# A change to a kernel

A Trainium2 kernel in raw Bass. Each change is traced through the code before it is run; then its result is given, and at the end why.

## The inputs

From the reference program:

~~~python
kernel_name = 'mk_adaln_attn_ffn_d1_seqx_r8_91f478'
~~~

The reference program's inputs, by name, type and shape:

~~~text
x: float32 [128, 32, 512]
cond_128: float32 [128, 128]
fside_S_0: float32 [32]
L0_cond_weight: float32 [32, 8, 9]
L0_cond_c_weight: float32 [32, 128]
L0_attn_q_codes: int32 [512, 4096]
L0_attn_q_scales: float32 [4, 4096]
L0_attn_k_codes: int32 [512, 1024]
L0_attn_k_scales: float32 [4, 1024]
L0_attn_v_codes: int32 [512, 1024]
L0_attn_v_scales: float32 [4, 1024]
L0_attn_o_codes: int32 [4096, 512]
L0_attn_o_scales: float32 [32, 512]
L0_cond2_W0: float32 [128, 128]
L0_cond2_b0: float32 [128]
L0_cond2_W1: float32 [128, 128]
L0_cond2_b1: float32 [128]
L0_cond2_W2: float32 [128, 8]
L0_cond2_b2: float32 [8]
L0_cond2_weight: float32 [8, 32, 32, 1]
L0_cond2_bias_k: float32 [8, 32]
L0_ffn_base_W: float32 [512, 512]
L0_ffn_gate_W: float32 [28, 512]
L0_ffn_lora_A: float32 [28, 8, 512]
L0_ffn_lora_B: float32 [28, 512, 8]
~~~

## The kernel

This version passes the check below. Parts that the changes do not touch are left out, as marked.

~~~python
from contextlib import ExitStack
import concourse.bass as bass
from concourse import mybir
F32 = mybir.dt.float32
F16 = mybir.dt.float16
BF16 = mybir.dt.bfloat16
I32 = mybir.dt.int32
U32 = mybir.dt.uint32
ALU = mybir.AluOpType
ACT = mybir.ActivationFunctionType
AX = mybir.AxisListType
P = 128
B, S, D = 128, 32, 512
TOKENS = B * S
TILES = TOKENS // P
TB = P // S
KT = D // P
CHUNK = 512
CHUNKS = TOKENS // CHUNK
# ... lines 20 to 26 stand in the diff
LT = LB + TAPS - 1
XTILES = 8
WKV, WQ, WO = 2 * KT * HD, KT * RF * HD, RF * D
WCODES = WKV + WQ + WO
PIECE = 1024
PIECES = WCODES // PIECE
FSCALE = 64.0
TINY = 1e-12
SM_SCALE = float(HD) ** -0.5
EXPERTS, RANK, LORA = 28, 8, 2.0
ER = EXPERTS * RANK
EH = ER // 2
GL = EXPERTS + ER
COND_K = 8
PASSES = ((0, 0), (0, 1), (1, 0))
class Rows:
    def __init__(self, nc):
        def dram(name, shape, dt=F16):
            return nc.dram_tensor(name, shape, dt, kind="Internal").ap()
        self.aggb = dram("aggb_rows", [B, S], F32)
        self.aggw = dram("aggw_rows", [B, 2, S * S])
# ... lines 48 to 54 stand in the diff
        banks = ctx.enter_context(nc.psum_tensor("banks", [P, 8, 512], F32))
        bank = [banks[:, n] for n in range(8)]
        accT = ctx.enter_context(nc.sbuf_tensor("accT", [P, NT, TOKENS], F32))
        hT = ctx.enter_context(nc.sbuf_tensor("hT", [P, CHUNKS, KT, 2, CHUNK], F16))
# ... lines 59 to 62 left out
class HeadWeights:
    def __init__(self, nc, c):
        def sb(name, shape, dt=F32):
            return c.enter_context(nc.sbuf_tensor(name, shape, dt))
        def sem(name):
            return c.enter_context(nc.semaphore(name))
        self.kv = sb("w_kv", [P, 2, WKV], F16)
# ... lines 70 to 76 stand in the diff
        self.rope_k = sb("rope_k", [P, 2, 2, S])
        self.cos2 = sb("cos2", [P, S])
        self.sin2 = sb("sin2", [P, S])
        self.mask_b = sb("mask_b", [P, CT * RF, S], BF16)
        self.ident = sb("ident", [P, P])
# ... lines 82 to 96 stand in the diff
        self.wait_piece(pool, g, 0)
        pool.tensor_scalar(self.kv[:, g % 2], self.codes[:, 0], -8.0, 1.0, ALU.add, ALU.mult).then_inc(self.piece_done, 1)
    def make_qo(self, pool, g, j):
        self.wait_piece(pool, g, j)
        dst = self.q[:, g % 2, (j - 1) * PIECE:j * PIECE] if j < 3 else self.o[:, g % 2, (j - 3) * PIECE:(j - 2) * PIECE]
        return pool.tensor_scalar(dst, self.codes[:, j % 2], -8.0, 1.0, ALU.add, ALU.mult).then_inc(self.piece_done, 1)
    def make_rope(self, pool, g):
        last_q = self.scales[:, g, 0:RF, KT - 1:KT].broadcast_to([P, RF, S])
        last_k = self.scales[:, g, K_ROW, KT - 1:KT].broadcast_to([P, S])
        for which, t in enumerate((self.cos2, self.sin2)):
            pool.tensor_tensor(self.rope_q[:, g % 2, which], t[:].unsqueeze(1).broadcast_to([P, RF, S]), last_q, ALU.mult)
            ins = pool.tensor_tensor(self.rope_k[:, g % 2, which], t[:], last_k, ALU.mult)
        return ins
def prepare_and_convolve(nc, c, a, bank, accT, hT, w, rows):
    def sb(name, shape, dt=F32):
        return c.enter_context(nc.sbuf_tensor(name, shape, dt))
    def sem(name):
        return c.enter_context(nc.semaphore(name))
    def sems(name, n):
        return [sem(f"{name}{m}") for m in range(n)]
    UNITS = KT * CGROUPS
    BLOCKS = P // LB
    HALF = P // 2
    xT = accT[:].rearrange("p n t -> p (n t)").rearrange("p (k g j b) -> p k g j b", k=KT, g=CGROUPS, j=BLOCKS)
    band = sb("band", [P, CGROUPS, CG, LT])
    h_f = sb("h_f", [P, 2, CG, P])
# ... lines 123 to 132 stand in the diff
    att = sb("att", [P, COND_K])
    att_T = sb("att_T", [COND_K, B])
    stat = sb("stat", [P, 4])
    agg_sb = sb("agg_sb", [P, S * S + S])
# ... lines 137 to 146 stand in the diff
    params_loaded = sem("params_loaded")
    kern_loaded = sem("kern_loaded")
    ident_loaded = sem("ident_loaded")
    band_loaded = sem("band_loaded")
    x_loaded = [sems(f"x_loaded{k}", CGROUPS) for k in range(KT)]
# ... lines 152 to 167 left out
    f_loaded = sems("f_loaded", 2)
    f_hi = sem("f_hi")
# ... lines 170 to 179 stand in the diff
    hT_hi = sem("hT_hi")
    hT_ready = sem("hT_ready")
# ... lines 182 to 195 left out
    def _(sp):
# ... lines 197 to 209 left out
        for dst, src in ((w.scales, a["scales"]), (w.cos2, a["cos2"]), (w.sin2, a["sin2"]), (mask_f, a["mask"])):
# ... lines 211 to 219 left out
        def store_f(m):
            _, dst, parts, cols = f_pieces[m]
# ... lines 222 to 233 left out
            load_f(j)
        for m in range(PIECES - 2, len(f_pieces)):
# ... lines 236 to 245 stand in the diff
    def _(pe):
        def conv(n):
# ... lines 248 to 258 left out
            for j in range(4):
                lo, hi = max(LB * j - PAD, 0), min(LB * j - PAD + LT, HALF)
                m0 = lo - (LB * j - PAD)
                pe.matmul(out[:, :, lo:hi], xT[:, k, g, j0 + j], band[:, g, :, m0:m0 + hi - lo], start=j == 0, stop=False,
                          skip_group_check=True)
# ... lines 264 to 273 left out
        def turn(t):
            u, half = t // 2, t % 2
            if t == 0:
                pe.wait_ge(ident_loaded, 16)
            pe.wait_ge(h_added, 2 * u + 2)
            if t >= 3:
                pe.wait_ge(hT_ready, t - 2)
            for s in range(4):
                mm = pe.transpose(bank[3 + t % 3][:, s * P:(s + 1) * P], h_f[:, u % 2, 4 * half + s], w.ident[:])
            mm.then_inc(hT_psum, 1)
# ... lines 284 to 301 left out
        for n in range(2 * UNITS):
# ... lines 303 to 308 left out
            if n in (4, 5):
# ... lines 310 to 312 left out
                m = n - 4
                pe.matmul(bank[7 - m], att_T[:], kern[:, 512 * m:512 * (m + 1)], start=True, stop=True).then_inc(agg_psum, 1)
# ... lines 315 to 323 stand in the diff
    def _(dve):
        def add_ctx(n):
# ... lines 326 to 350 left out
        def tables(m):
# ... lines 352 to 361 left out
            elif m == 4:
                dve.wait_ge(scale_step, 2)
                dve.tensor_tensor(w.scales[:], w.scales[:], w.ratios[:], ALU.add).then_inc(scale_step, 1)
            elif m < 5 + NKV // 2:
                dve.wait_ge(scale_step, 3)
                heads = slice(2 * (m - 5), 2 * (m - 4))
                dve.reciprocal(recips[:, heads], w.scales[:, heads]).then_inc(scale_step, 1)
# ... lines 369 to 390 stand in the diff
            dve.scalar_tensor_tensor(out=agg_hl[:, 1, cols], in0=agg_sb[:, cols], scalar=FSCALE, in1=agg_hl[:, 0, cols],
                                     op0=ALU.mult, op1=ALU.subtract).then_inc(agg_low, 1)
        def f_lows(m):
            _, _, parts, cols = f_pieces[m]
# ... lines 395 to 402 left out
        for n in range(2 * UNITS):
# ... lines 404 to 409 left out
            if n in (5, 6):
                m = n - 5
                dve.wait_ge(agg_psum, m + 1)
                dve.tensor_copy(agg_sb[:, 512 * m:512 * (m + 1)], bank[7 - m]).then_inc(agg_done, 1)
            if n == 7:
                dve.wait_ge(agg_psum, 3)
# ... lines 416 to 426 stand in the diff
                f_lows((n - 13) // 2)
        for t in range(2 * UNITS - 3, 2 * UNITS):
# ... lines 429 to 431 left out
        for n, (bias, src) in enumerate(((b0, bank[7]), (b1, bank[6]))):
# ... lines 433 to 456 left out
def attention_and_ffn(nc, c, a, banks, accT, hT, w, rows, out):
    def sb(name, shape, dt=F32):
        return c.enter_context(nc.sbuf_tensor(name, shape, dt))
    def sem(name):
        return c.enter_context(nc.semaphore(name))
    def sems(name, n):
        return [sem(f"{name}{m}") for m in range(n)]
    STEPS = NKV * CHUNKS
    FIRST = (0, 0, 0)
# ... lines 466 to 475 stand in the diff
    stats = sb("stats", [P, 3, CT * RF])
    o_hl = sb("o_hl", [P, 2, RF, CHUNK], F16)
    w_ready = sem("w_ready")
    mixw_zeroed = sem("mixw_zeroed")
    q_psum = sems("q_psum", RF)
# ... lines 481 to 483 left out
    v_psum = sem("v_psum")
    v_scaled = sem("v_scaled")
    scores_psum = sem("scores_psum")
    mask_written = sem("mask_written")
    pv_psum = sems("pv_psum", TB)
    o_psum = sems("o_psum", NT)
    o_scaled = sems("o_scaled", NT)
    k_moved = sem("k_moved")
    k_cos_done = sem("k_cos_done")
    k_sin_done = sem("k_sin_done")
# ... lines 494 to 504 stand in the diff
    exp_done = sem("exp_done")
    sum_done = sem("sum_done")
    inv_done = sem("inv_done")
    probs = sem("probs")
# ... lines 509 to 519 left out
    aggb = hT[:, 4:6].rearrange("p c k a t -> p (c k a t)").bitcast(F32)
    x_f = hT[:, 6:8].rearrange("p c k a t -> p (c k a t)").bitcast(F32).rearrange("p (t d) -> p t d", d=D)
    x_hl = w.q[:, 0].rearrange("p (n h d) -> p n h d", n=2, h=2)
# ... lines 523 to 536 stand in the diff
    mixw_loaded = sem("mixw_loaded")
    aggb_loaded = sem("aggb_loaded")
    iota_loaded = sem("iota_loaded")
    x_loaded = sems("xt_loaded", XTILES)
# ... lines 541 to 562 left out
    s_bank, kv_bank = banks[:, 6], banks[:, 7]
# ... lines 564 to 576 left out
    def at(step):
        return step[0] * CHUNKS + step[1]
# ... lines 579 to 585 left out
    def table(t, parts=slice(0, P)):
# ... lines 587 to 589 left out
    def _(sp):
        def wait_chunk(ch):
# ... lines 592 to 594 left out
            sp.wait_ge(v_psum, KT * (STEPS - CHUNKS + ch + 1))
        x_rows = a["x"].rearrange("(t p) l -> t p l", p=P)
        out_rows = out.rearrange("(t p) l -> t p l", p=P)
        def load_x(t):
            sp.dma_start(tile_of(t), x_rows[t]).then_inc(x_loaded[t % XTILES], 16)
# ... lines 600 to 620 stand in the diff
            g, ch, _ = i
            if g < NKV - 1:
# ... lines 623 to 634 left out
            elif ch == 6:
                load_mixw(1)
                wait_chunk(5)
                sp.dma_start(aggb, rows.aggb.rearrange("b s -> (b s)").partition_broadcast(P)).then_inc(aggb_loaded, 16)
        def load_mixw(h):
# ... lines 640 to 659 stand in the diff
        wait_chunk(7)
        for t in range(XTILES // 2, XTILES):
            load_x(t)
        for t in range(TILES - 1):
            store(t)
# ... lines 665 to 672 left out
    def _(pe):
        def project_q(n, tile, kt):
            if kt:
                pe.wait_ge(q_scaled[tile], 3 * at(n) + kt)
# ... lines 677 to 685 stand in the diff
                mm = pe.matmul(banks[:, tile], w.q[:, n[2], kt * RF * HD + tile * HD:kt * RF * HD + (tile + 1) * HD],
                               hT[:, n[1], kt, hp], start=kt == 0 and hp == 0, stop=hp == 1, skip_group_check=True)
            mm.then_inc(q_psum[tile], 1)
        def project_k(n, kt):
            if kt:
                pe.wait_ge(k_scaled, 3 * at(n) + kt)
            else:
                if n[1] == 0 and n[0]:
                    pe.wait_ge(w_ready, n[0])
                if at(n):
                    pe.wait_ge(v_moved, at(n))
            for hp in range(2):
                mm = pe.matmul(kv_bank, w.kv[:, n[2], kt * HD:(kt + 1) * HD], hT[:, n[1], kt, hp],
                               start=kt == 0 and hp == 0, stop=hp == 1, skip_group_check=True)
            mm.then_inc(k_psum, 1)
        def project_v(n, kt):
            if kt:
# ... lines 703 to 717 stand in the diff
            if at(i) == 0:
                pe.matmul(s_bank, w.ident_b[:], w.mask_b[:].rearrange("p n s -> p (n s)"), start=True, stop=False,
                          skip_group_check=True)
            for j in range(CT):
                for b in range(TB):
                    t = j * P + b * S
                    mm = pe.matmul(s_bank[b * S:(b + 1) * S, j * P:(j + 1) * P], k_f[:, 0, t:t + S], q_f[:, :, t:t + S],
                                   start=False, stop=j == CT - 1, skip_group_check=True)
            mm.then_inc(scores_psum, 1)
        def values(p, blocks):
            if blocks[0] == 0:
                if at(p):
# ... lines 730 to 739 stand in the diff
            for j in range(CT):
                for m, (vp, pp) in enumerate(PASSES):
                    for b in blocks:
                        block_rows = slice(b * S, (b + 1) * S)
                        mm = pe.matmul(pv_bank(p, b)[:, j * P:(j + 1) * P], v_hl[block_rows, p[1] % 2, vp, j],
                                       pT_hl[block_rows, pp, j * P:(j + 1) * P], start=j == 0 and m == 0, stop=m == 2, skip_group_check=True)
                        if j == CT - 1 and m == 2:
                            mm.then_inc(pv_psum[b], 1)
        def output(p, tile, h):
            if h:
# ... lines 750 to 756 stand in the diff
            for op in range(2):
                mm = pe.matmul(o_bank(tile), w.o[:, p[2], h * D + tile * P:h * D + (tile + 1) * P], o_hl[:, op, h],
                               start=h == 0 and op == 0, stop=op == 1, skip_group_check=True)
            mm.then_inc(o_psum[tile], 1)
        def transpose_acc(t):
# ... lines 762 to 768 left out
            for k in range(KT):
                mm = pe.transpose(xT_bank[:, k * P:(k + 1) * P], accT[:, k, t * P:(t + 1) * P], w.ident[:])
# ... lines 771 to 829 left out
        def lora_transpose(t):
# ... lines 831 to 835 left out
            for h in range(2):
                mm = pe.transpose(loraT_bank[:, h * P:(h + 1) * P], lora[:, t % 2, h * EH:(h + 1) * EH], w.ident[:])
            mm.then_inc(loraT_psum, 1)
        def lora_out(t):
# ... lines 840 to 842 left out
            for h in range(2):
                for i, (lp, wp) in enumerate(PASSES):
                    mm = pe.matmul(base_bank(t), loraT[:, t % 2, lp, h], lb[:, wp, h], start=False,
                                   stop=h == 1 and i == 2, skip_group_check=True)
            mm.then_inc(ffn_psum, 1)
# ... lines 848 to 923 stand in the diff
        project_k(FIRST, 0)
        project_q(FIRST, 1, 0)
        project_q(FIRST, 0, 1)
# ... lines 927 to 935 left out
        project_q(FIRST, 3, 2)
        project_q(FIRST, 1, 3)
        project_k(FIRST, 3)
# ... lines 939 to 953 stand in the diff
        scores(LAST)
        output(PRIOR, 0, 2)
# ... lines 956 to 1025 left out
    @block.vector
    def _(dve):
# ... lines 1028 to 1039 stand in the diff
        def turn_cos(n, pair):
# ... lines 1041 to 1064 stand in the diff
        def write_mask(i):
            if at(i):
# ... lines 1067 to 1078 left out
        def softmax_T(i):
            dve.wait_ge(probs, at(i) + 1)
            if at(i):
                dve.wait_ge(p_ready, at(i))
            dve.transpose(pT[:], sc[:]).then_inc(probs_T, 1)
        def out_low(p, b):
            dve.wait_ge(out_hi[b], at(p) + 1)
            hi, lo = (o_hl[:, part].rearrange("p h (j b q) -> p b j h q", b=TB, q=S)[:, b] for part in range(2))
            dve.tensor_tensor(lo, pv_bank(p, b).rearrange("p (j h q) -> p j h q", h=RF, q=S), hi, ALU.subtract).then_inc(out_ready[b], 1)
# ... lines 1088 to 1148 left out
        def finish(t):
# ... lines 1150 to 1152 left out
            dve.scalar_tensor_tensor(out=res[:, t % 2], in0=base_bank(t), scalar=1 / FSCALE, in1=tile_of(t),
                                     op0=ALU.mult, op1=ALU.add).then_inc(res_done, 1)
        def body(n, i, p, r):
# ... lines 1156 to 1214 stand in the diff
        scores_T(LAST)
        softmax_max(LAST)
# ... lines 1217 to 1265 left out
        for c in range(2):
# ... lines 1267 to 1269 left out
            dve.scalar_tensor_tensor(out=res[:, t % 2, half(c)], in0=end_bank(c), scalar=1 / FSCALE, in1=tile_of(t)[:, half(c)],
                                     op0=ALU.mult, op1=ALU.add).then_inc(res_done, 1)
    @block.gpsimd
    def _(pool):
        def rotate_k_sin(n):
# ... lines 1275 to 1282 stand in the diff
            ins.then_inc(k_sin_done, 1)
        def rotate_k_cos(n):
            pool.wait_ge(k_sin_done, at(n) + 1)
            pool.tensor_tensor(by_s(k_f[:, 0]), by_s(k_f[:, 0]), table(w.rope_k[:, n[2], 0]), ALU.mult).then_inc(k_cos_done, 1)
        def add_k(n):
# ... lines 1288 to 1299 stand in the diff
                               ALU.subtract).then_inc(shifted, 1)
        def normalize(i):
            pool.wait_ge(inv_done, at(i) + 1)
            pool.tensor_tensor(by_s(sc[:]), by_s(sc[:]), stats[:, 2].unsqueeze(2).broadcast_to([P, CT * RF, S]),
# ... lines 1304 to 1322 stand in the diff
        def dequantize(i):
            g, ch, _ = i
            if g == NKV - 1:
                if ch in (3, 4):
                    for tile in range(RF):
                        pool.wait_ge(q_psum[tile], KT * at(i))
                    pool.wait_ge(k_psum, KT * at(i))
                    pool.wait_ge(v_psum, KT * at(i))
                    pool.memset(part[ch - 1].bitcast(F32), 0.0).then_inc(mixw_zeroed, 1)
                return
            if ch == 0:
                if g:
                    pool.wait_ge(v_psum, KT * CHUNKS * g)
                w.make_kv(pool, g + 1)
            elif 2 <= ch < 6:
                if ch == 2 and g:
                    for tile in range(RF):
                        pool.wait_ge(q_psum[tile], KT * CHUNKS * g)
                if ch == 4 and g:
                    for tile in range(NT):
                        pool.wait_ge(o_psum[tile], RF * CHUNKS * g)
                w.make_qo(pool, g + 1, ch - 1)
            elif ch == 6:
                w.make_rope(pool, g + 1).then_inc(w_ready, 1)
        def x_low(t):
            pool.wait_ge(xs_hi, t + 1)
            pool.tensor_tensor(x_hl[:, t % 2, 1], tile_of(t), x_hl[:, t % 2, 0], ALU.subtract).then_inc(xs_ready, 1)
        def y_low(t):
            pool.wait_ge(y_hi, t + 1)
            pool.tensor_tensor(y_hl[:, t % 2, 1], y_f[:, t % 2], y_hl[:, t % 2, 0], ALU.subtract).then_inc(y_ready, 1)
# ... lines 1353 to 1378 stand in the diff
        v_high(LAST)
        v_low(LAST)
        y_low(0)
        normalize(LAST)
        x_low(2)
        p_high(LAST)
# ... lines 1385 to 1392 left out
    def _(act):
# ... lines 1394 to 1399 stand in the diff
                act.wait_ge(scores_psum, at(n))
            act.activation(k_f[:, 0], kv_bank, ACT.Copy).then_inc(k_moved, 1)
        def scale_o(p, tile, h):
            act.wait_ge(o_psum[tile], RF * at(p) + h + 1)
            act.activation(o_bank(tile), o_bank(tile), ACT.Copy, scale=w.ratios[:, p[0], RF + tile, h:h + 1]).then_inc(o_scaled[tile], 1)
        def out_high(p, b):
            act.wait_ge(pv_psum[b], at(p) + 1)
            hi = o_hl[:, 0].rearrange("p h (j b q) -> p b j h q", b=TB, q=S)[:, b]
            act.activation(hi, pv_bank(p, b).rearrange("p (j h q) -> p j h q", h=RF, q=S), ACT.Copy).then_inc(out_hi[b], 1)
# ... lines 1409 to 1414 stand in the diff
        def y_high(t):
            act.wait_ge(y_added, t + 1)
            act.activation(y_hl[:, t % 2, 0], y_f[:, t % 2], ACT.Copy).then_inc(y_hi, 1)
# ... lines 1418 to 1420 left out
        def lora_high(t):
            act.wait_ge(loraT_psum, t + 1)
            act.activation(loraT[:, t % 2, 0], loraT_bank.rearrange("p (h t) -> p h t", h=2), ACT.Copy).then_inc(loraT_hi, 1)
# ... lines 1424 to 1466 stand in the diff
                scale_q(n, 2, 2)
            if p:
                scale_o(p, 2, 2)
# ... lines 1470 to 1475 stand in the diff
        scale_q(FIRST, 0, 1)
        scale_q(FIRST, 2, 0)
        scale_q(FIRST, 1, 1)
        scale_q(FIRST, 0, 2)
        scale_q(FIRST, 3, 1)
        scale_q(FIRST, 1, 2)
        scale_q(FIRST, 2, 1)
        scale_q(FIRST, 3, 2)
# ... lines 1484 to 1496 stand in the diff
        scale_o(PRIOR, 1, 2)
        x_high(1)
        exp(LAST)
# ... lines 1500 to 1545 left out
def kernel(**inputs):
# ... lines 1547 to 1550 left out
    def cols(codes, perm=None):
        n = codes.shape[1] // NKV
        return codes.reshape(KT, P, NKV, n).transpose(2, 1, 0, 3).reshape(NKV, P, KT * n)
    def split_dims(m, heads):
        return m.reshape(m.shape[0], heads, HD // 2, 2).transpose(0, 1, 3, 2).reshape(m.shape[0], -1)
    codes = np.concatenate([
        cols(split_dims(i["L0_attn_k_codes"], NKV)), cols(i["L0_attn_v_codes"]),
        cols(split_dims(i["L0_attn_q_codes"], 32)),
        i["L0_attn_o_codes"].reshape(NKV, RF, P, D).transpose(0, 2, 1, 3).reshape(NKV, P, RF * D)], axis=2)
# ... lines 1560 to 1566 stand in the diff
    band = np.zeros((CG, LB, CGROUPS, CG, LT), np.float32)
    taps = i["L0_cond_weight"].reshape(CGROUPS, CG, CG, TAPS).transpose(2, 0, 1, 3)
    for at in range(LB):
        band[:, at, :, :, at:at + TAPS] = taps[..., ::-1]
    t, s = np.arange(S)[:, None], np.arange(S)[None, :]
    arrays = {
        "x": i["x"].reshape(TOKENS, D),
        "xT": i["x"].reshape(B, CGROUPS, CG, KT, P // LB, LB).transpose(2, 5, 3, 1, 4, 0).reshape(P, KT, CGROUPS, P // LB, B),
        "band": band.reshape(P, CGROUPS, CG, LT),
        "params": np.concatenate([
# ... lines 1577 to 1584 stand in the diff
        "scales": scales,
        "base_T": i["L0_ffn_base_W"].T.reshape(KT, P, D).transpose(1, 0, 2),
# ... lines 1587 to 1593 left out
        "mask": np.tile(np.where(t > s, np.float32(-1e30), np.float32(0)), (TB, 1)),
# ... lines 1595 to 1603 left out
~~~

## The check

Each version is built for the chip and then run in the instruction-level simulator with its race detector on. The run must end, and the outputs must be finite and agree with the reference within bounds. A version can fail by a data race, a semaphore race, a deadlock, NaN or inf, wrong values, a read of memory that it has not written, or a refusal by the build. The simulator fills memory that was never written with NaN and refuses most reads of bytes that still belong to an earlier tile.

## Change 1, to the kernel above

~~~diff
--- before.py
+++ after.py
@@ -20,7 +20,7 @@
 CT = CHUNK // P
 NKV, RF, HD = 8, 4, 128
 NT = D // P
-ROWS, K_ROW = RF + NT + 1, RF + NT
+ROWS, K_ROW, V_ROW = RF + NT + 2, RF + NT, RF + NT + 1
 TAPS, PAD, CGROUPS = 9, 4, 4
 CG = S // CGROUPS
 LB = P // CG
@@ -48,7 +48,6 @@
         self.base = dram("base_rows", [P, 2, KT, D])
         self.gl = dram("gl_rows", [P, 2, KT, GL])
         self.lb = dram("lb_rows", [EH, 2, 2, D])
-        self.vt = dram("vt_rows", [NKV, KT * HD], F32)
 def layer(nc, a, out):
     rows = Rows(nc)
     with ExitStack() as ctx:
@@ -70,7 +69,6 @@
         self.q = sb("w_q", [P, 2, WQ], F16)
         self.o = sb("w_o", [P, 2, WO], F16)
         self.codes = sb("codes", [P, 2, PIECE], I32)
-        self.v_table = sb("v_table", [P, 2, KT, HD])
         self.scales = sb("scales", [P, NKV, ROWS, KT])
         self.ratios = sb("ratios", [P, NKV, ROWS, KT])
         self.rope_q = sb("rope_q", [P, 2, 2, RF, S])
@@ -82,15 +80,12 @@
         self.ident_b = sb("ident_b", [P, P], BF16)
         self.codes_loaded = [sem(f"codes_loaded{n}") for n in range(2)]
         self.piece_done = sem("piece_done")
-        self.v_table_loaded = sem("v_table_loaded")
     def load_piece(self, sp, a, g, j):
         if j >= 2:
             sp.wait_ge(self.piece_done, PIECES * g + j - 1)
         elif g:
             sp.wait_ge(self.piece_done, PIECES * g - j)
         sp.dma_start(self.codes[:, j % 2], a["codes"][g, :, j * PIECE:(j + 1) * PIECE]).then_inc(self.codes_loaded[j % 2], 16)
-    def load_v_table(self, sp, rows, g):
-        sp.dma_start(self.v_table[:, g % 2].rearrange("p k d -> p (k d)"), rows.vt[g].partition_broadcast(P)).then_inc(self.v_table_loaded, 16)
     def wait_piece(self, pool, g, j):
         pool.wait_ge(self.codes_loaded[j % 2], 16 * ((PIECES + 1 - j % 2) // 2 * g + j // 2 + 1))
     def make_kv(self, pool, g):
@@ -123,10 +118,10 @@
     params = sb("params", [P, a["params"].shape[1]])
     at = 0
     parts = []
-    for cols in (B, P, 1, S, S, P, 1, COND_K, COND_K, NKV * KT):
+    for cols in (B, P, 1, S, S, P, 1, COND_K, COND_K):
         parts.append(params[:, at:at + cols])
         at += cols
-    cond_T, w0, b0, cw_T, fside, w1, b1, w2, b2, v_scales = parts
+    cond_T, w0, b0, cw_T, fside, w1, b1, w2, b2 = parts
     kern = sb("kern", [COND_K, S * S + S])
     ctx_sb = sb("ctx_sb", [P, S])
     hid = sb("hid", [P, 2, B])
@@ -137,10 +132,6 @@
     mask_f = sb("mask_f", [P, S])
     recips = sb("recips", [P, NKV, ROWS, KT])
     agg_hl = sb("agg_hl", [P, 2, S * S], F16)
-    v_inv = sb("v_inv", [P, NKV, KT])
-    v_ratios = sb("v_ratios", [P, NKV, KT])
-    v_mask = sb("v_mask", [P, NKV, KT])
-    v_rows = sb("v_rows", [NKV * KT, HD])
     f_src = sb("f_src", [P, 2, 512])
     f_hl = sb("f_hl", [P, 2, 2, 512], F16)
     zeroed = sem("zeroed")
@@ -170,10 +161,6 @@
     f_low = sem("f_low")
     f_stored = sems("f_stored", 2)
     scale_step = sem("scale_step")
-    v_step = sem("v_step")
-    v_rows_psum = sem("v_rows_psum")
-    v_rows_done = sem("v_rows_done")
-    v_rows_stored = sem("v_rows_stored")
     conv_psum = sem("conv_psum")
     h_added = sem("h_added")
     hT_psum = sem("hT_psum")
@@ -236,10 +223,7 @@
             store_f(m)
             if m + 2 < len(f_pieces):
                 load_f(m + 2)
-        sp.wait_ge(v_rows_done, 1)
-        sp.dma_start(rows.vt.rearrange("g (k d) -> (g k) d", d=HD), v_rows[:]).then_inc(v_rows_stored, 16)
         sp.wait_ge(agg_stored, 32)
-        sp.wait_ge(v_rows_stored, 16)
         for m in range(2):
             sp.wait_ge(f_stored[m], 16 * len(f_pieces) // 2)
     @block.tensor
@@ -315,9 +299,6 @@
             if n == 6:
                 pe.wait_ge(agg_done, 1)
                 pe.matmul(bank[7][:, 0:S], att_T[:], kern[:, S * S:], start=True, stop=True).then_inc(agg_psum, 1)
-            if n == 18:
-                pe.wait_ge(v_step, 6)
-                pe.transpose(bank[6][0:NKV * KT, 0:HD], v_ratios[:].rearrange("p g k -> p (g k)"), w.ident[:]).then_inc(v_rows_psum, 1)
         turn(2 * UNITS - 2)
         turn(2 * UNITS - 1)
     @block.vector
@@ -369,22 +350,6 @@
             else:
                 dve.wait_ge(scale_step, 3 + NKV // 2)
                 dve.tensor_tensor(w.ratios[:, :, :, 0:KT - 1], w.scales[:, :, :, 0:KT - 1], recips[:, :, :, 1:KT], ALU.mult)
-        def v_table(m):
-            vs = v_scales.rearrange("p (g k) -> p g k", k=KT)
-            if m:
-                dve.wait_ge(v_step, m)
-            if m == 0:
-                dve.tensor_tensor(v_inv[:], vs, vs, ALU.mult).then_inc(v_step, 1)
-            elif m == 1:
-                dve.tensor_scalar(v_mask[:], v_inv[:], TINY * TINY, 2 * TINY, ALU.is_lt, ALU.mult).then_inc(v_step, 1)
-            elif m == 2:
-                dve.tensor_tensor(vs, vs, v_mask[:], ALU.add).then_inc(v_step, 1)
-            elif m == 3:
-                dve.reciprocal(v_inv[:], vs).then_inc(v_step, 1)
-            elif m == 4:
-                dve.tensor_tensor(v_ratios[:, :, 0:KT - 1], vs[:, :, 0:KT - 1], v_inv[:, :, 1:KT], ALU.mult).then_inc(v_step, 1)
-            else:
-                dve.tensor_copy(v_ratios[:, :, KT - 1], vs[:, :, KT - 1]).then_inc(v_step, 1)
         def agg_lows(m):
             dve.wait_ge(agg_hi, 1)
             cols = slice(512 * m, 512 * (m + 1))
@@ -416,11 +381,6 @@
                 dve.tensor_copy(agg_sb[:, S * S:], bank[7][:, 0:S]).then_inc(agg_done, 1)
             if n in (10, 11):
                 agg_lows(n - 10)
-            if 8 <= n < 14:
-                v_table(n - 8)
-            if n == 19:
-                dve.wait_ge(v_rows_psum, 1)
-                dve.tensor_copy(v_rows[:], bank[6][0:NKV * KT, 0:HD]).then_inc(v_rows_done, 1)
             if n >= 12 and n % 2 == 0:
                 tables(n // 2 - 6)
             if 13 <= n < 13 + 2 * len(f_pieces) and n % 2:
@@ -466,10 +426,10 @@
     BEFORE, PRIOR, LAST = ((NKV - 1, ch, (NKV - 1) % 2) for ch in range(CHUNKS - 3, CHUNKS))
     q_f = sb("q_f", [P, RF, CHUNK])
     q_sin = sb("q_sin", [P, 2, CHUNK])
-    q_sw = sb("q_sw", [P, 2, CHUNK])
     k_f = sb("k_f", [P, 2, CHUNK])
     v_hl = sb("v_hl", [P, 2, 2, CT, HD], F16)
-    v_f = sb("v_f", [P, CT, HD])
+    v_f = sb("v_f", [P, CHUNK])
+    vT_hl = sb("vT_hl", [P, 2, CHUNK], F16)
     sc = sb("sc", [P, CHUNK])
     pT = sb("pT", [P, CHUNK])
     pT_hl = sb("pT_hl", [P, 2, CHUNK], F16)
@@ -494,11 +454,11 @@
     k_ready = sem("k_ready")
     q_cos_done = sems("q_cos_done", 2)
     q_sin_done = sems("q_sin_done", 2)
-    q_swapped = sems("q_swapped", 2)
     q_ready = sems("q_ready", 2)
     v_hi = sem("v_hi")
     v_moved = sem("v_moved")
     v_ready = sem("v_ready")
+    v_turned = sem("v_turned")
     sc_read = sem("sc_read")
     max_done = sem("max_done")
     shifted = sem("shifted")
@@ -523,14 +483,14 @@
     y_hl = w.o[:, 0].rearrange("p (n h d) -> p n h d", n=2, h=2)
     y_f = w.codes[:, 0].bitcast(F32).rearrange("p (n d) -> p n d", n=2)
     res = w.codes[:, 1].bitcast(F32).rearrange("p (n d) -> p n d", n=2)
-    lora = q_sw[:, 0, 0:2 * ER].rearrange("p (n e) -> p n e", n=2)
+    lora = q_sin[:, 0, 0:2 * ER].rearrange("p (n e) -> p n e", n=2)
     loraT = w.kv[0:EH, 0].rearrange("p (n l h t) -> p n l h t", n=2, l=2, h=2)
     iota = sb("iota", [P, EXPERTS])
     logits = sb("logits", [P, 2, EXPERTS])
     top = sb("top", [P, 2, 8])
     top_at = sb("top_at", [P, 2, 8], U32)
     topv = sb("topv", [P, 2, 8])
-    gates = q_sw[:, 1, 0:4 * EXPERTS].rearrange("p (n m e) -> p n m e", n=2, m=2)
+    gates = sb("gates", [P, 2, 2, EXPERTS])
     base_loaded = sem("base_loaded")
     gl_loaded = sem("gl_loaded")
     lb_loaded = sem("lb_loaded")
@@ -600,21 +560,16 @@
         def store(t):
             sp.wait_ge(res_done, t + 1)
             sp.dma_start(out_rows[t], res[:, t % 2]).then_inc(out_stored[t % 2], 16)
-        def swap(n, pair):
-            sp.wait_ge(q_sin_done[pair], at(n) + 1)
-            if pair or at(n):
-                sp.wait_ge(q_ready[1 - pair], at(n) + pair)
-            for h in range(2):
-                sp.dma_start(q_sw[64 * h:64 * (h + 1)], q_sin[64 * (1 - h):64 * (2 - h)]).then_inc(q_swapped[pair], 16)
+        def turn_v(n):
+            sp.wait_ge(v_ready, at(n) + 1)
+            if at(n) >= 2:
+                sp.wait_ge(pv_psum[TB - 1], at(n) - 1)
+            sp.dma_start(v_hl[:, n[1] % 2].rearrange("p v j d -> p (v j) d"), vT_hl[:].rearrange("p v t -> p (v t)"),
+                         transpose=True).then_inc(v_turned, 16)
         def load_weights(i):
             g, ch, _ = i
-            if g + 1 < NKV:
-                if ch in (1, 3, 4):
-                    w.load_piece(sp, a, g + 1, {1: 2, 3: 3, 4: 4}[ch])
-                if ch == 2:
-                    if g:
-                        sp.wait_ge(v_moved, CHUNKS * g)
-                    w.load_v_table(sp, rows, g + 1)
+            if g + 1 < NKV and ch in (1, 3, 4):
+                w.load_piece(sp, a, g + 1, {1: 2, 3: 3, 4: 4}[ch])
             if g + 2 < NKV and ch in (5, 6):
                 w.load_piece(sp, a, g + 2, 6 - ch)
         def load_ffn(i):
@@ -640,20 +595,16 @@
             for b in range(TB):
                 sp.dma_start(mixw[b * S:(b + 1) * S, h, :, b * S:(b + 1) * S],
                              rows.aggw[:, h].rearrange("(t b) (i o) -> b i t o", b=TB, i=S)[b]).then_inc(mixw_loaded, 16)
-        w.load_v_table(sp, rows, 0)
         for j in range(2):
             w.load_piece(sp, a, 1, j)
         def body(n, i, p, r):
-            if i:
-                swap(i, 1)
+            if n:
+                turn_v(n)
             if i:
                 load_weights(i)
                 load_ffn(i)
-            if n:
-                swap(n, 0)
-        swap(FIRST, 0)
+        turn_v(FIRST)
         program(body)
-        swap(LAST, 1)
         wait_chunk(6)
         for t in range(XTILES // 2):
             load_x(t)
@@ -677,9 +628,9 @@
             else:
                 if n[1] == 0 and n[0]:
                     pe.wait_ge(w_ready, n[0])
-                if at(n) and tile in (0, 2):
+                if at(n) and tile in (0, 3):
+                    pe.wait_ge(q_sin_done[tile // 2], at(n))
                     pe.wait_ge(q_cos_done[tile // 2], at(n))
-                    pe.wait_ge(q_sin_done[tile // 2], at(n))
                 if tile == 1 and at(n) >= 2:
                     pe.wait_ge(out_ready[3], at(n) - 1)
             for hp in range(2):
@@ -703,15 +654,13 @@
                 pe.wait_ge(v_scaled, 3 * at(n) + kt)
             else:
                 pe.wait_ge(k_moved, at(n) + 1)
-            for j in range(CT):
-                for hp in range(2):
-                    mm = pe.matmul(kv_bank[:, j * HD:(j + 1) * HD], hT[:, n[1], kt, hp, j * P:(j + 1) * P],
-                                   w.kv[:, n[2], (KT + kt) * HD:(KT + kt + 1) * HD], start=kt == 0 and j == 0 and hp == 0,
-                                   stop=hp == 1, skip_group_check=True)
+            for hp in range(2):
+                mm = pe.matmul(kv_bank, w.kv[:, n[2], (KT + kt) * HD:(KT + kt + 1) * HD], hT[:, n[1], kt, hp],
+                               start=kt == 0 and hp == 0, stop=hp == 1, skip_group_check=True)
             mm.then_inc(v_psum, 1)
         def scores(i):
+            pe.wait_ge(k_ready, at(i) + 1)
             pe.wait_ge(q_ready[1], at(i) + 1)
-            pe.wait_ge(k_ready, at(i) + 1)
             pe.wait_ge(q_ready[0], at(i) + 1)
             if at(i):
                 pe.wait_ge(mask_written, at(i))
@@ -730,10 +679,10 @@
                     pe.wait_ge(acc_added[3], at(p))
                     pe.wait_ge(acc_added[2], at(p))
                 pe.wait_ge(p_ready, at(p) + 1)
-                pe.wait_ge(v_ready, at(p) + 1)
+                pe.wait_ge(v_turned, 16 * (at(p) + 1))
                 if p != LAST:
+                    pe.wait_ge(q_sin_done[0], at(p) + 2)
                     pe.wait_ge(q_cos_done[0], at(p) + 2)
-                    pe.wait_ge(q_sin_done[0], at(p) + 2)
             else:
                 for b in range(2):
                     pe.wait_ge(out_ready[b], at(p) + 1)
@@ -750,7 +699,7 @@
                 pe.wait_ge(o_scaled[tile], 3 * at(p) + h)
             else:
                 if tile == 0:
-                    for b in (1, 2, 0, 3):
+                    for b in (0, 1, 2, 3):
                         pe.wait_ge(out_ready[b], at(p) + 1)
                 if tile >= 2:
                     pe.wait_ge(acc_added[tile - 2], at(p) + 1)
@@ -848,76 +797,72 @@
         def body(n, i, p, r):
             if n:
                 project_q(n, 0, 0)
+            if i:
+                project_v(i, 0)
             if p:
                 values(p, range(TB))
             if n:
                 project_q(n, 0, 1)
             if i:
-                project_v(i, 2)
-            if n:
-                project_q(n, 2, 0)
+                project_v(i, 1)
+            if n:
                 project_q(n, 3, 0)
-                project_q(n, 1, 0)
                 project_q(n, 0, 2)
             if i:
+                project_v(i, 2)
+            if n:
+                project_q(n, 1, 0)
+                project_q(n, 2, 0)
+            if i:
                 project_v(i, 3)
-            if n:
-                project_q(n, 2, 1)
-                project_q(n, 1, 1)
             if p:
                 output(p, 0, 0)
                 output(p, 1, 0)
             if n:
+                project_q(n, 1, 1)
                 project_k(n, 0)
             if p:
                 output(p, 0, 1)
-            if n:
-                project_q(n, 3, 1)
-            if p:
                 output(p, 1, 1)
-            if n:
-                project_k(n, 1)
-            if p:
-                output(p, 0, 2)
             if i:
                 scores(i)
             if p:
+                output(p, 0, 2)
                 output(p, 1, 2)
+            if n:
+                project_k(n, 1)
+                project_q(n, 1, 2)
+            if p:
                 output(p, 0, 3)
-            if n:
+                output(p, 1, 3)
+            if n:
+                project_q(n, 3, 1)
+                project_q(n, 1, 3)
+            if p:
+                output(p, 2, 0)
+                output(p, 3, 0)
+            if n:
+                project_q(n, 0, 3)
                 project_k(n, 2)
-                project_q(n, 1, 2)
-            if p:
-                output(p, 1, 3)
-            if n:
-                project_q(n, 0, 3)
-            if p:
-                output(p, 2, 0)
+                project_q(n, 2, 1)
+            if p:
+                output(p, 2, 1)
+                output(p, 3, 1)
+            if n:
+                project_q(n, 3, 2)
+                project_q(n, 2, 2)
+            if p:
+                output(p, 2, 2)
             if n:
                 project_k(n, 3)
-                project_q(n, 1, 3)
-            if p:
-                output(p, 3, 0)
-                output(p, 2, 1)
-            if n:
-                project_v(n, 0)
-            if p:
-                output(p, 3, 1)
-            if n:
-                project_q(n, 2, 2)
-            if p:
-                output(p, 2, 2)
-            if n:
-                project_v(n, 1)
             if p:
                 output(p, 3, 2)
             if n:
-                project_q(n, 3, 2)
+                project_q(n, 2, 3)
             if p:
                 output(p, 2, 3)
                 output(p, 3, 3)
             if n:
-                project_q(n, 2, 3)
                 project_q(n, 3, 3)
         project_q(FIRST, 0, 0)
         project_q(FIRST, 3, 0)
@@ -939,15 +884,15 @@
         project_q(FIRST, 2, 2)
         project_q(FIRST, 3, 3)
         project_q(FIRST, 2, 3)
-        project_v(FIRST, 0)
-        project_v(FIRST, 1)
         program(body)
+        project_v(LAST, 0)
         values(PRIOR, range(TB))
-        project_v(LAST, 2)
+        project_v(LAST, 1)
         output(PRIOR, 0, 0)
         output(PRIOR, 1, 0)
+        project_v(LAST, 2)
+        output(PRIOR, 0, 1)
         project_v(LAST, 3)
-        output(PRIOR, 0, 1)
         transpose_acc(0)
         output(PRIOR, 1, 1)
         transpose_acc(1)
@@ -1028,12 +973,16 @@
         def scale_k(n, kt):
             dve.wait_ge(k_psum, KT * at(n) + kt + 1)
             dve.tensor_scalar(kv_bank, kv_bank, w.ratios[:, n[0], K_ROW, kt:kt + 1], None, ALU.mult).then_inc(k_scaled, 1)
-        def turn(n, pair, which, dst):
-            t = w.rope_q[:, n[2], which, 2 * pair:2 * pair + 2].unsqueeze(2).broadcast_to([P, 2, CHUNK // S, S])
-            q = banks[:, 2 * pair:2 * pair + 2].rearrange("p t (b s) -> p t b s", s=S)
+        def scale_v(n, kt):
+            dve.wait_ge(v_psum, KT * at(n) + kt + 1)
+            dve.tensor_scalar(kv_bank, kv_bank, w.ratios[:, n[0], V_ROW, kt:kt + 1], None, ALU.mult).then_inc(v_scaled, 1)
+        def turn(n, pair, which, src, dst):
+            n_parts = src.stop - src.start
+            t = w.rope_q[src, n[2], which, 2 * pair:2 * pair + 2].unsqueeze(2).broadcast_to([n_parts, 2, CHUNK // S, S])
+            q = banks[src, 2 * pair:2 * pair + 2].rearrange("p t (b s) -> p t b s", s=S)
             return dve.tensor_tensor(dst.rearrange("p t (b s) -> p t b s", s=S), q, t, ALU.mult)
         def wait_q(n, pair):
-            for tile in ((1, 0), (3, 2))[pair]:
+            for tile in ((0, 1), (3, 2))[pair]:
                 dve.wait_ge(q_psum[tile], KT * at(n) + KT)
             if n[1] == 0 and n[0]:
                 dve.wait_ge(w_ready, n[0])
@@ -1041,24 +990,14 @@
             wait_q(n, pair)
             if at(n):
                 dve.wait_ge(scores_psum, at(n))
-            turn(n, pair, 0, q_f[:, 2 * pair:2 * pair + 2]).then_inc(q_cos_done[pair], 1)
+            turn(n, pair, 0, slice(0, P), q_f[:, 2 * pair:2 * pair + 2]).then_inc(q_cos_done[pair], 1)
         def turn_sin(n, pair):
+            if pair or at(n):
+                dve.wait_ge(q_ready[1 - pair], at(n) + pair)
             wait_q(n, pair)
-            if pair or at(n):
-                dve.wait_ge(q_swapped[1 - pair], 32 * (at(n) + pair))
-            turn(n, pair, 1, q_sin[:]).then_inc(q_sin_done[pair], 1)
-        def scale_v(n, kt):
-            dve.wait_ge(v_psum, KT * at(n) + kt + 1)
-            if n[1] == 0 and kt == 0:
-                dve.wait_ge(w.v_table_loaded, 16 * (n[0] + 1))
-            v = kv_bank.rearrange("p (j d) -> p j d", d=HD)
-            table = w.v_table[:, n[2], kt].unsqueeze(1).broadcast_to([P, CT, HD])
-            if kt < KT - 1:
-                dve.tensor_tensor(v, v, table, ALU.mult).then_inc(v_scaled, 1)
-            else:
-                if at(n):
-                    dve.wait_ge(v_ready, at(n))
-                dve.tensor_tensor(v_f[:], v, table, ALU.mult).then_inc(v_moved, 1)
+            for h in range(2):
+                ins = turn(n, pair, 1, slice(64 * (1 - h), 64 * (2 - h)), q_sin[64 * h:64 * (h + 1)])
+            ins.then_inc(q_sin_done[pair], 1)
         def scores_T(i):
             dve.wait_ge(scores_psum, at(i) + 1)
             dve.transpose(sc[:], s_bank).then_inc(sc_read, 1)
@@ -1156,59 +1095,50 @@
             if i:
                 turn_cos(i, 1)
                 turn_sin(i, 1)
+                scale_v(i, 1)
             if p:
                 out_low(p, 3)
-            if i:
-                scale_v(i, 2)
-            if p:
-                out_low(p, 0)
                 out_low(p, 2)
                 out_low(p, 1)
+                out_low(p, 0)
+            if n:
+                scale_k(n, 0)
             if i:
-                scale_v(i, KT - 1)
                 write_mask(i)
             if n:
-                scale_k(n, 0)
                 scale_k(n, 1)
             if i:
                 scores_T(i)
                 softmax_max(i)
             if p:
                 add_out(p, 0)
-            if n:
-                scale_k(n, 2)
-            if p:
                 add_out(p, 1)
             if i:
                 softmax_sum(i)
                 softmax_inverse(i)
             if n:
-                turn_sin(n, 0)
-                scale_v(n, 0)
+                scale_k(n, 2)
                 turn_cos(n, 0)
             if i:
                 softmax_T(i)
             if n:
-                scale_v(n, 1)
+                turn_sin(n, 0)
             if p:
                 add_out(p, 2)
                 add_out(p, 3)
         scale_k(FIRST, 0)
         scale_k(FIRST, 1)
         scale_k(FIRST, 2)
+        turn_cos(FIRST, 0)
         turn_sin(FIRST, 0)
-        scale_v(FIRST, 0)
-        turn_cos(FIRST, 0)
-        scale_v(FIRST, 1)
         program(body)
         turn_cos(LAST, 1)
         turn_sin(LAST, 1)
+        scale_v(LAST, 1)
         out_low(PRIOR, 3)
-        scale_v(LAST, 2)
-        out_low(PRIOR, 0)
         out_low(PRIOR, 2)
         out_low(PRIOR, 1)
-        scale_v(LAST, KT - 1)
+        out_low(PRIOR, 0)
         write_mask(LAST)
         add_x(0)
         add_x(1)
@@ -1275,8 +1205,7 @@
             pool.wait_ge(k_moved, at(n) + 1)
             if at(n):
                 pool.wait_ge(k_ready, at(n))
-            if at(n) >= 1:
-                pool.wait_ge(probs, at(n) + 0)
+            pool.wait_ge(q_ready[0], at(n) + 1)
             for h in range(2):
                 src = slice(64 * (1 - h), 64 * (2 - h))
                 ins = pool.tensor_tensor(by_s(k_f[64 * h:64 * (h + 1), 1]), by_s(k_f[src, 0]), table(w.rope_k[:, n[2], 1], src), ALU.mult)
@@ -1288,12 +1217,9 @@
             pool.wait_ge(k_cos_done, at(n) + 1)
             pool.tensor_tensor(k_f[:, 0], k_f[:, 0], k_f[:, 1], ALU.add).then_inc(k_ready, 1)
         def add_q(n, pair):
-            pool.wait_ge(q_swapped[pair], 32 * (at(n) + 1))
-            pool.wait_ge(q_cos_done[pair], at(n) + 1)
-            if at(n) == 0 and pair == 0:
-                pool.wait_ge(k_sin_done, 1)
+            pool.wait_ge(q_sin_done[pair], at(n) + 1)
             q = q_f[:, 2 * pair:2 * pair + 2]
-            pool.tensor_tensor(q, q, q_sw[:], ALU.add).then_inc(q_ready[pair], 1)
+            pool.tensor_tensor(q, q, q_sin[:], ALU.add).then_inc(q_ready[pair], 1)
         def shift(i):
             pool.wait_ge(max_done, at(i) + 1)
             pool.tensor_tensor(by_s(sc[:]), by_s(sc[:]), stats[:, 0].unsqueeze(2).broadcast_to([P, CT * RF, S]),
@@ -1304,19 +1230,17 @@
                                ALU.mult).then_inc(probs, 1)
         def p_high(i):
             pool.wait_ge(probs_T, at(i) + 1)
-            if i != LAST:
-                pool.wait_ge(k_sin_done, at(i) + 2)
             if at(i):
                 pool.wait_ge(pv_psum[TB - 1], at(i))
             pool.tensor_copy(pT_hl[:, 0], pT[:]).then_inc(p_hi, 1)
         def v_high(n):
             pool.wait_ge(v_moved, at(n) + 1)
-            if at(n) >= 2:
-                pool.wait_ge(pv_psum[TB - 1], at(n) - 1)
-            pool.tensor_copy(v_hl[:, n[1] % 2, 0], v_f[:]).then_inc(v_hi, 1)
+            if at(n):
+                pool.wait_ge(v_turned, 16 * at(n))
+            pool.tensor_copy(vT_hl[:, 0], v_f[:]).then_inc(v_hi, 1)
         def v_low(n):
             pool.wait_ge(v_hi, at(n) + 1)
-            pool.tensor_tensor(v_hl[:, n[1] % 2, 1], v_f[:], v_hl[:, n[1] % 2, 0], ALU.subtract).then_inc(v_ready, 1)
+            pool.tensor_tensor(vT_hl[:, 1], v_f[:], vT_hl[:, 0], ALU.subtract).then_inc(v_ready, 1)
         def p_low(i):
             pool.wait_ge(p_hi, at(i) + 1)
             pool.tensor_tensor(pT_hl[:, 1], pT[:], pT_hl[:, 0], ALU.subtract).then_inc(p_ready, 1)
@@ -1353,26 +1277,24 @@
         def body(n, i, p, r):
             if i:
                 rotate_k_cos(i)
+                add_q(i, 1)
                 add_k(i)
-                add_q(i, 1)
+                dequantize(i)
+                shift(i)
                 v_high(i)
                 v_low(i)
-                dequantize(i)
-                shift(i)
                 normalize(i)
-            if n:
-                rotate_k_sin(n)
-            if i:
                 p_high(i)
                 p_low(i)
             if n:
                 add_q(n, 0)
+                rotate_k_sin(n)
+        add_q(FIRST, 0)
         rotate_k_sin(FIRST)
-        add_q(FIRST, 0)
         program(body)
         rotate_k_cos(LAST)
+        add_q(LAST, 1)
         add_k(LAST)
-        add_q(LAST, 1)
         x_low(0)
         x_low(1)
         shift(LAST)
@@ -1394,6 +1316,9 @@
         def scale_q(n, tile, kt):
             act.wait_ge(q_psum[tile], KT * at(n) + kt + 1)
             act.activation(banks[:, tile], banks[:, tile], ACT.Copy, scale=w.ratios[:, n[0], tile, kt:kt + 1]).then_inc(q_scaled[tile], 1)
+        def scale_v(n, kt):
+            act.wait_ge(v_psum, KT * at(n) + kt + 1)
+            act.activation(kv_bank, kv_bank, ACT.Copy, scale=w.ratios[:, n[0], V_ROW, kt:kt + 1]).then_inc(v_scaled, 1)
         def move_k(n):
             act.wait_ge(k_psum, KT * at(n) + KT)
             if at(n):
@@ -1409,6 +1334,11 @@
         def exp(i):
             act.wait_ge(shifted, at(i) + 1)
             act.activation(sc[:], sc[:], ACT.Exp, scale=SM_SCALE).then_inc(exp_done, 1)
+        def move_v(n):
+            act.wait_ge(v_psum, KT * at(n) + KT)
+            if at(n):
+                act.wait_ge(v_ready, at(n))
+            act.activation(v_f[:], kv_bank, ACT.Copy, scale=w.scales[:, n[0], V_ROW, KT - 1:KT]).then_inc(v_moved, 1)
         def x_high(t):
             act.wait_ge(x_ready, t + 1)
             act.activation(x_hl[:, t % 2, 0], tile_of(t), ACT.Copy).then_inc(xs_hi, 1)
@@ -1424,43 +1354,48 @@
         def body(n, i, p, r):
             if n:
                 scale_q(n, 0, 0)
-            if p:
+            if i:
+                scale_v(i, 0)
+            if p:
+                out_high(p, 1)
+                out_high(p, 2)
                 out_high(p, 3)
-                out_high(p, 2)
                 out_high(p, 0)
             if n:
                 scale_q(n, 0, 1)
-            if p:
-                out_high(p, 1)
-            if n:
-                scale_q(n, 2, 0)
+                scale_q(n, 3, 0)
+                scale_q(n, 0, 2)
+            if i:
+                scale_v(i, 2)
+            if n:
                 scale_q(n, 1, 0)
-                scale_q(n, 3, 0)
-                scale_q(n, 2, 1)
+            if i:
+                move_v(i)
             if p:
                 scale_o(p, 0, 0)
                 scale_o(p, 1, 0)
+            if n:
+                scale_q(n, 1, 1)
+            if p:
                 scale_o(p, 0, 1)
                 scale_o(p, 1, 1)
             if n:
-                scale_q(n, 0, 2)
+                scale_q(n, 2, 0)
             if p:
                 scale_o(p, 0, 2)
-            if n:
-                scale_q(n, 1, 1)
-            if p:
                 scale_o(p, 1, 2)
             if n:
-                scale_q(n, 3, 1)
                 scale_q(n, 1, 2)
             if i:
                 exp(i)
+            if n:
+                scale_q(n, 3, 1)
             if p:
                 scale_o(p, 2, 0)
-            if n:
-                move_k(n)
-            if p:
                 scale_o(p, 3, 0)
+            if n:
+                scale_q(n, 2, 1)
+            if p:
                 scale_o(p, 2, 1)
                 scale_o(p, 3, 1)
             if n:
@@ -1470,6 +1405,7 @@
                 scale_o(p, 3, 2)
             if n:
                 scale_q(n, 3, 2)
+                move_k(n)
         scale_q(FIRST, 0, 0)
         scale_q(FIRST, 3, 0)
         scale_q(FIRST, 1, 0)
@@ -1484,13 +1420,16 @@
         move_k(FIRST)
         scale_q(FIRST, 2, 2)
         program(body)
+        scale_v(LAST, 0)
+        out_high(PRIOR, 1)
+        out_high(PRIOR, 2)
         out_high(PRIOR, 3)
-        out_high(PRIOR, 2)
         out_high(PRIOR, 0)
-        out_high(PRIOR, 1)
         scale_o(PRIOR, 0, 0)
         scale_o(PRIOR, 1, 0)
+        scale_v(LAST, 2)
         scale_o(PRIOR, 0, 1)
+        move_v(LAST)
         scale_o(PRIOR, 1, 1)
         x_high(0)
         scale_o(PRIOR, 0, 2)
@@ -1560,7 +1499,8 @@
     scales = np.concatenate([
         split_dims(i["L0_attn_q_scales"], 32).reshape(KT, NKV, RF, P).transpose(3, 1, 2, 0),
         i["L0_attn_o_scales"].reshape(NKV, RF, NT, P).transpose(3, 0, 2, 1),
-        split_dims(i["L0_attn_k_scales"], NKV).reshape(KT, NKV, 1, P).transpose(3, 1, 2, 0)], axis=2)
+        split_dims(i["L0_attn_k_scales"], NKV).reshape(KT, NKV, 1, P).transpose(3, 1, 2, 0),
+        i["L0_attn_v_scales"].reshape(KT, NKV, 1, P).transpose(3, 1, 2, 0)], axis=2)
     inv_freq = (1.0 / np.float32(10000.0) ** (np.arange(0, HD, 2, dtype=np.float32) / np.float32(HD))).astype(np.float32)
     f = np.arange(S, dtype=np.float32)[None, :] * inv_freq[:, None]
     cos, sin = np.cos(f), np.sin(f)
@@ -1577,8 +1517,7 @@
             i["cond_128"].T, i["L0_cond2_W0"], i["L0_cond2_b0"].reshape(P, 1), i["L0_cond_c_weight"].T,
             np.broadcast_to(i["fside_S_0"].reshape(1, S), (P, S)), i["L0_cond2_W1"],
             i["L0_cond2_b1"].reshape(P, 1), i["L0_cond2_W2"],
-            np.broadcast_to(i["L0_cond2_b2"].reshape(1, COND_K), (P, COND_K)),
-            i["L0_attn_v_scales"].reshape(KT, NKV, HD).transpose(2, 1, 0).reshape(HD, NKV * KT)], axis=1),
+            np.broadcast_to(i["L0_cond2_b2"].reshape(1, COND_K), (P, COND_K))], axis=1),
         "kern": np.concatenate([i["L0_cond2_weight"].reshape(COND_K, S, S).transpose(0, 2, 1).reshape(COND_K, S * S),
                                 i["L0_cond2_bias_k"].reshape(COND_K, S)], axis=1),
         "codes": codes,
~~~

### Trace

1. Hunks in diff order.
   - Constants: ROWS grows from 9 to 10, with V_ROW = 9.
   - The DRAM row table `vt`, the SBUF `v_table`, `v_table_loaded`, `v_step`, the v_rows buffers and their DMAs go.
   - `params` loses 32 columns on both the host and device side.
   - PE, setup phase: the transpose at n == 18 goes. DVE: the `v_table` steps go.
   - Attention buffers: `q_sw` goes, `v_f` becomes [P, 512], `vT_hl` [P, 2, 512] F16 appears, and `lora` and `gates` move.
   - Semaphores: `q_swapped` goes, `v_turned` appears.
   - SP: `swap` goes; `turn_v` (DMA transpose vT_hl to v_hl) appears, and `body` now runs `turn_v(n)` ahead of `load_weights(i)`.
   - PE: `project_q` waits on tiles 0 and 3, `project_v` produces a transposed V, `values` waits on `v_turned`, and `body` is reordered.
   - DVE: `scale_v` for kt 1, `turn_sin` crosses partition halves, and `body` is reordered.
   - Pool: `add_q`, `rotate_k_sin`, `p_high`, `v_high` and `v_low` change, and `dequantize(i)` moves ahead of `v_high(i)`.
   - ACT: `scale_v` for kt 0 and 2, `move_v`, and a reordered body.
   - Host: V scales join `scales`; params shrink.

2. V scales. The host concatenates 4 + 4 + 1 + 1 = 10 rows, equal to ROWS. `tables` works on whole `w.scales` and on all rows of the ratios, so V_ROW receives ratios for kt 0 to 2. `move_v` uses `w.scales[..., V_ROW, 3:4]`. With V transposed, head dimension lies on partitions, which suits a [P, 1] scale. Closed.

3. V layout. `project_v` takes [P, 128] stationary codes and [P, 512] moving data, writing [128, 512] fp32, one bank. `vT_hl` viewed as [128, 1024] F16 transposes into eight 128-column blocks, (v j) by d. The Trainium skill's DMA page asks for HWDGE, a 2-byte dtype, an SBUF destination and a partition count that is a multiple of 16; an SP DMA of F16 with 128 partitions meets all four. All transposes come from SP, so one stream. Closed.

4. Are the semaphore increments on `v_scaled` ordered, now that ACT and DVE both raise it? ACT raises kt 0, PE waits `3 * at(n) + 1`, its `v_psum` lets DVE raise kt 1, and PE waits again before ACT raises kt 2. Each increment follows a wait on the previous one. Closed.

5. Can `turn_sin` overwrite `q_sin` early? For pair 1 it waits `q_ready[0] >= at + 1`; for pair 0 of a later step, `q_ready[1] >= at`. Each is the previous reader. The output lands in the other half, while both inputs share the `src` half, so the start partitions of the inputs agree. `add_q` waits only for sin, but cos is issued ahead of sin in both pairs, and VectorE's queue is strict FIFO. Tile 3 is projected ahead of tile 2 in `body`, so the bank wait on tile 3 covers both banks of pair 1.

6. Buffers for V. `v_high` waits `v_turned >= 16 * at(n)` before overwriting `vT_hl`; `move_v` waits `v_ready >= at(n)` before overwriting `v_f`; `turn_v` waits `pv_psum[3] >= at(n) - 1` before reusing a `v_hl` slot. These close the WAR hazards.

7. Step relation in `program`, whose body is left out: FIRST is projected before it and `scores(LAST)` and `values(PRIOR, ...)` follow it, so the printed prologue and epilogue fix n as the step after i. On SP, `turn_v(FIRST)` precedes the loop and the body handles n, which also fits. Question: does `turn_v(n)` hold back a load that the producer of V for n requires?

8. Weight pieces: WCODES = 1024 + 2048 + 2048 = 5120, so PIECES = 5. SP loads piece 2 at ch 1, piece 3 at ch 3 and piece 4 at ch 4. Pool at ch runs `w.make_qo(pool, g + 1, ch - 1)`, so ch 2 uses piece 1, ch 3 piece 2, ch 4 piece 3, ch 5 piece 4.

9. First trips, g = 0. Before the loop SP loads (1, 0) and (1, 1), then waits in `turn_v(FIRST)` for `v_ready >= 1`. Pool at i = 0 runs `make_kv`, then `v_high` and `v_low`, so the value arrives. SP body i = 0 does `turn_v(1)`; Pool supplies `v_ready` 2. SP body i = 1 waits `v_ready >= 3` for `turn_v(2)` before loading piece 2. Pool at i = 2 dequantizes piece 1, already loaded, then raises `v_ready` to 3. Piece 2 is loaded, with `piece_done >= 6` met. Pool at i = 3 uses it and raises `v_ready` to 4; SP body i = 2 proceeds.

10. SP body i = 3: `turn_v(n)` has n = 4, and its first line is `sp.wait_ge(v_ready, at(n) + 1)`, that is 5. Only after it comes `load_weights(i)`, which issues piece (1, 3). Pool body i = 4 issues `rotate_k_cos`, `add_q`, `add_k`, then `dequantize(i)`. Here ch = 4 and g = 0, so it calls `make_qo(pool, 1, 3)`, whose `wait_piece` demands `codes_loaded[1] >= 16 * (2 * 1 + 1 + 1) = 64`. Odd loads issued by then are (0, 1), (0, 3) and (1, 1): 48. The fourth is (1, 3), behind SP's wait. The increment of `v_ready` to 5 comes from `v_low(4)`, behind Pool's wait. SP waits for Pool and Pool for SP.

11. Does anything else break that circle? `v_ready` has one incrementer, `v_low`; `load_piece` for g + 1 with j = 3 has one issuer, the `{1: 2, 3: 3, 4: 4}` entry. The early loads for g + 2 cover only j = 0 and 1. In the old code SP waited on q sums for step i or on sin for n, and `v_high(i)` preceded `dequantize(i)`, so no such circle formed. The same circle would appear for piece 4 at i = 5.

12. Weighing. The cycle rests on in-order queues alone and occurs on every schedule at step 4 of the first group. The riskiest accesses otherwise, the `vT_hl` and `q_sin` reuse, are closed by their waits. The omitted body of `program` is bound by the printed prologue and epilogue. An earlier race or a builder refusal of the transpose stays a small possibility. The forecast is a hang between SP's `turn_v(4)` and Pool's `dequantize(4)`.

Verdict before the run: it deadlocks (chance of passing: 4 in 100).

### Result

The version deadlocked.

~~~text
DeadlockException: Deadlock detected!
simulate(): machine quiescent with 56 timeline(s) still parked — deadlock:
  core 0 I-16109: parked on SemWait { wait: SyncWait { sync_type: semaphore, id: 197, ant_name: Some("exp_done"), wait_mode: sem_ge_imm, wait_value: Some(5), wait_reg: None }, receive_overhead_ns: 7 }
  core 0 I-20713: parked on SemWait { wait: SyncWait { sync_type: semaphore, id: 101, ant_name: Some("codes_loaded1"), wait_mode: sem_ge_imm, wait_value: Some(64), wait_reg: None }, receive_overhead_ns: 35 }
  core 0 I-2238: parked on SemWait { wait: SyncWait { sync_type: semaphore, id: 178, ant_name: Some("o_scaled2"), wait_mode: sem_ge_imm, wait_value: Some(10), wait_reg: None }, receive_overhead_ns: 29 }
[cut]
~~~

## Trying a fix

Step 10 found this fault: the parked wait on `codes_loaded1` for 64 is Pool's `wait_piece(pool, 1, 3)`, while `exp_done` at 5 and `o_scaled2` at 10 are its consequences. Issuing `load_weights(i)` before `turn_v(n)` releases that piece, and also piece 4.

~~~diff
--- before.py
+++ after.py
@@ -599,9 +599,9 @@
             w.load_piece(sp, a, 1, j)
         def body(n, i, p, r):
-            if n:
-                turn_v(n)
             if i:
                 load_weights(i)
                 load_ffn(i)
+            if n:
+                turn_v(n)
         turn_v(FIRST)
         program(body)
~~~

The weight loads of step i now stand behind no wait for `v_ready` later than that of step i, and their own waits ask only for dequantizing at step i - 1 or earlier, so Pool at step i + 1 finds its piece before SP waits for that step's `v_ready`. Semaphore counts and memory totals stay the same. The left-out lines of `load_ffn` could hide a wait, and the last group and the FFN tail were never reached, so a second fault may show there. The printed queue orders show no further circle, which makes a pass likely. Chance of passing: 86 in 100.

The patched version deadlocked.

~~~text
DeadlockException: Deadlock detected!
simulate(): machine quiescent with 28 timeline(s) still parked — deadlock:
  core 0 I-1221: parked on SemWait { wait: SyncWait { sync_type: semaphore, id: 192, ant_name: Some("v_ready"), wait_mode: sem_ge_imm, wait_value: Some(64), wait_reg: None }, receive_overhead_ns: 0 }
  core 0 I-13821: parked on DeviceAcquire { device: Engine { engine: PE, component: WAIT_STAGE }, role: OTHER, parts: DeviceParts { mask: 65535, mode: 0 } }
  core 0 I-13821: parked on SemWait { wait: SyncWait { sync_type: semaphore, id: 231, ant_name: Some("x_ready"), wait_mode: sem_ge_imm, wait_value: Some(1), wait_reg: None }, receive_overhead_ns: 29 }
  core 0 I-13822: parked on DeviceAcquire { device: Engine { engine: PE, component: WAIT_STAGE }, role: OTHER, parts: DeviceParts { mask: 65535, mode: 0 } }
[cut]
~~~

### A second try, on top of the first

The first fault is gone: the run now reaches the last step, where another circle that it hid shows. `v_ready` at 64 is SP's `turn_v(LAST)`, since `at(LAST)` is 63. It stands ahead of `wait_chunk(6)` and `load_x(0)`. The message, which is cut, also shows a wait for `x_ready` at 1; the first add likely needs the loaded x. Pool's tail issues `x_low(0)` before `v_high(LAST)` and `v_low(LAST)`. It waits for `xs_hi`, raised by `x_high(0)`, which waits for `x_ready` at 1. So SP waits for Pool, and Pool for SP's load. Replacing `swap(LAST, 1)` by `turn_v` set this off. The repair tried here frees the V turn from x: both Pool calls go ahead of `x_low(0)`, which leaves SP's loop free of a special case.

~~~diff
--- before.py
+++ after.py
@@ -1296,9 +1296,9 @@
         add_q(LAST, 1)
         add_k(LAST)
+        v_high(LAST)
+        v_low(LAST)
         x_low(0)
         x_low(1)
         shift(LAST)
-        v_high(LAST)
-        v_low(LAST)
         y_low(0)
         normalize(LAST)
~~~

`v_high(LAST)` needs `move_v(LAST)`, which ACT issues before `x_high(0)`, and `project_v(LAST, 3)`, which PE issues before `transpose_acc(0)`. Neither depends on x, so `v_ready` reaches 64 and SP goes on to `load_x(0)`. The two calls touch only `v_f` and `vT_hl`, and no count changes. The left-out tail, with `lora` now in `q_sin`, has not run to its end and could still hold a race or wrong values; a pass stays likely. Chance of passing: 85 in 100.

The patched version passed the check.

The run confirms that the two patched orders together pass the check; the first alone deadlocked, the second was not run alone, and nothing was run on a chip. The last patch cures the second circle. Pool's `x_low(0)`, `x_low(1)` and `shift(LAST)` now queue behind V's halves. Placing `turn_v(LAST)` after SP's first `load_x` calls would be another way. In SP's order `turn_v(LAST)` runs in the last trip of `body`, where `swap(LAST, 0)` stood, and not in the place of `swap(LAST, 1)`. That `add_x` waits for a loaded x was guessed. The first try's "show no further circle" was false: all but that link stood in the printed loop bodies and tails.

## Why change 1 failed

The deciding rule is that each queue works in order, so a wait may not stand ahead of an issue that its own producer needs. Before the change, `load_weights(i)` preceded `swap(n, 0)`, and `v_low(i)` preceded `dequantize(i)`. Neither queue then held the other's need behind its own wait.

With the loads first, `load_weights(3)` stands behind `turn_v(3)` and no later turn, and `turn_v(3)` needs `v_ready` 4. Pool's trip 3 supplies that with piece 2, and piece 3 follows.

The same rule decides the tail. `turn_v(LAST)` stood ahead of the x loads on SP, while its producer `v_low(LAST)` stood behind `x_low(0)` on Pool. Before the change, `swap(LAST, 1)` stood ahead of `wait_chunk(6)` and the x loads, and it waited on `q_sin_done[1]` and `q_ready[0]`, which need no x.

A chip would hang too: the code's waits cannot be met, and the Trainium skill's page on debugging hangs names unsatisfiable semaphore waits as a cause.

The trace in hindsight. The forecast of a deadlock was right, and step 10 decided it. Step 10's count of 48 rests on the group 0 loads, whose calls are partly left out; the run parked on `codes_loaded1` at the 64 that the step named. Step 7 inferred the step relation from the prologue and epilogue because `program` is omitted; the parked waits support p = i - 1. The result and the later runs settle the doubt in step 12 about an earlier race or a build refusal.

The trace did not examine the tail, where `turn_v(LAST)` preceded the x loads while Pool's `v_low(LAST)` followed `x_low(0)`. The first try's run showed that second circle, and the patched version removes both.

To carry over. When a wait for the next step is placed ahead of loads on one queue, check whether the engine that satisfies it needs one of those loads first. Compare the order of both queues at the first trip that uses a late piece, and again in the tail after the loop.
